# A change to a kernel

A Trainium2 kernel in raw Bass. Each change is traced through the code before it is run; then its result is given, and at the end why.

## The inputs

From the reference program:

~~~python
kernel_name = 'mk_adaln_d1_jaxref_r8_2b9e6b'
~~~

The reference program's inputs, by name, type and shape:

~~~text
L0_attn_x: float32 [16, 512, 128]
L0_attn_ln_g: float32 [128]
L0_attn_ln_b: float32 [128]
L0_attn_Wq: float32 [128, 1024]
L0_attn_Wk: float32 [128, 1024]
L0_attn_Wv: float32 [128, 1024]
L0_attn_Wo: float32 [1024, 128]
L0_ffn_w_gate: float32 [352, 128]
L0_ffn_w_up: float32 [352, 128]
L0_ffn_w_down: float32 [128, 352]
L0_c: float32 [16, 128]
L0_wmod: float32 [128, 768]
~~~

## The kernel

This version passes the check below. Parts that the changes do not touch are left out, as marked.

~~~python
from contextlib import ExitStack
import numpy as np
import concourse.bass as bass
from concourse import mybir
F32 = mybir.dt.float32
I32 = mybir.dt.int32
ALU = mybir.AluOpType
ACT = mybir.ActivationFunctionType
AX_X = mybir.AxisListType.X
P = 128
B = 16
NC = 4
D = 128
# ... lines 14 to 23 left out
FI = 352
QB = 16
NBF = D // QB
NBI = FI // QB
MIDS = (0.25, 0.75, 1.25, 1.75, 2.5, 3.5, 5.0)
STEPS = (0.5, 0.5, 0.5, 0.5, 1.0, 1.0, 2.0)
FI_CHUNKS = [(0, 128), (128, 128), (256, FI - 256)]
GB_N = 4
G = B // GB_N
# ... lines 33 to 35 left out
def wait_apart(eng, sem, count, passed):
    eng.wait_ge(sem, count)
    eng.sem_inc(passed, 1)
class Chain:
    def __init__(self, eng, sem):
        self.eng, self.sem, self.n, self.base = eng, sem, 0, 0
    def inc(self, ins):
        ins.then_inc(self.sem, 1)
        self.n += 1
        return self.n
    def wait(self, n=None):
        self.eng.wait_ge(self.sem, self.base + (self.n if n is None else n))
    def link(self, ins):
        self.inc(ins)
        self.wait()
def make_identity(nc, pool, ident, sem, count, value=1.0):
    nc.gpsimd.memset(ident, 0.0).then_inc(sem, 1)
    pool.wait_ge(sem, count + 1)
    nc.gpsimd.affine_select(out=ident, in_=ident, compare_op=ALU.not_equal, fill=value, base=0,
                            pattern=[[-1, ident.shape[1]]], channel_multiplier=1).then_inc(sem, 1)
def bcast(ap, dim, n):
    a = ap.unsqueeze(dim)
    shape = list(a.shape)
    shape[dim] = n
    return a.to_broadcast(shape)
def token_stats(nc, ch, x, raw, mv, done, passed):
    for t in range(NC):
        ch.inc(nc.vector.bn_stats(raw[:, t], x[:, t]))
    wait_apart(ch.eng, ch.sem, ch.base + ch.n, passed)
    for t in range(NC):
        last = nc.vector.bn_aggr(mv[:, t], raw[:, t:t + 1])
    last.then_inc(done, 1)
def rsqrt_on_pool(nc, pool, rstd, var, nhalf, sem, n):
    nc.gpsimd.tensor_scalar(rstd, var, LN_EPS, None, ALU.add).then_inc(sem, 1)
    pool.wait_ge(sem, n + 1)
    return nc.gpsimd.tensor_tensor(rstd, rstd, nhalf, ALU.pow)
def front_pass(nc, x, ln_g, ln_b, c, wmod, s_mod, s_c, s_xnt, s_base):
    with ExitStack() as ctx:
        sb = lambda name, shape, dt=F32: ctx.enter_context(nc.sbuf_tensor("f_" + name, shape, dt))
        ps = lambda name, shape: ctx.enter_context(nc.psum_tensor("f_" + name, shape, F32))
        sem = lambda name: ctx.enter_context(nc.semaphore("f_" + name))
        ident = sb("ident", [P, P])
        c_sb, c_act, c_t = sb("c", [B, D]), sb("c_act", [B, D]), sb("c_t", [P, B])
        wmod_sb = sb("wmod", [P, NMOD, D])
        mod, mabs, msgn = sb("mod", [B, NMOD, D]), sb("mabs", [B, D]), sb("msgn", [B, D])
        lng, lnb = sb("lng", [P, D]), sb("lnb", [P, D])
        nhalf = sb("nhalf", [P, NC])
        two = lambda name, shape: [sb(f"{name}{s}", shape) for s in range(2)]
        xs, hs, ns = (two(n, [P, GB_N, NC, D]) for n in ("x", "h", "xn"))
        xt, cm, bs = (two(n, [P, GB_N, NC, D]) for n in ("xt", "cm", "base"))
        md = two("md", [P, GB_N, 3, D])
        raw = sb("raw", [P, GB_N, NC, 6])
        mv, rstd, nm = two("mv", [P, GB_N, NC, 2]), two("rstd", [P, GB_N, NC]), two("nm", [P, GB_N, NC])
        p_t = [ps(f"pt{i}", [P, NC, D]) for i in range(2)]
        p_c = [ps(f"pc{i}", [P, NC, D]) for i in range(2)]
        p_m, p_ct = ps("pm", [B, 2, BANK]), ps("pct", [P, B])
# ... lines 92 to 94 left out
        x_in = [sem(f"x_in{s}") for s in range(2)]
        saved = [sem(f"saved{s}") for s in range(2)]
        stat_ok, rstd_ok, nm_ok, hat_ok = (sem(n) for n in ("stat_ok", "rstd_ok", "nm_ok", "hat_ok"))
        pool_chain, dve_chain, passed = sem("pool_chain"), sem("dve_chain"), sem("passed")
        xn_ok, base_ok, mm_ok, evac_ok = (sem(n) for n in ("xn_ok", "base_ok", "mm_ok", "evac_ok"))
        LOADS, STORES = 16 * 2 * GB_N, 16 * 3 * GB_N
        AHEAD, EVAC_AHEAD = 2 * GB_N, 2
        CONSTS = 16 * 4
        with nc.Block() as block:
            @block.sync
            def _(sp):
# ... lines 106 to 112 left out
                def load(g, s):
                    for bb in range(GB_N):
                        b = g * GB_N + bb
                        sp.wait_ge(base_ok, b + 1)
                        sp.dma_start(xs[s][:, bb], x[b].rearrange("(c p) d -> p c d", p=P)).then_inc(x_in[s], 16)
                        sp.dma_start(md[s][:, bb], s_mod[b, 0:3, :].partition_broadcast(P)).then_inc(x_in[s], 16)
                def store(g, s):
                    for bb in range(GB_N):
                        b = g * GB_N + bb
                        sp.wait_ge(evac_ok, b + 1 + EVAC_AHEAD)
                        sp.dma_start(s_xnt[b], xt[s][:, bb]).then_inc(saved[s], 16)
                        sp.dma_start(s_c[b], cm[s][:, bb]).then_inc(saved[s], 16)
                        sp.wait_ge(base_ok, b + 1 + AHEAD)
                        sp.dma_start(s_base[b], bs[s][:, bb]).then_inc(saved[s], 16)
                for s in range(2):
                    load(s, s)
                with sp.Fori(0, G // 2 - 1) as gg:
                    for s in range(2):
                        store(gg * 2 + s, s)
                        load(gg * 2 + (s + 2), s)
                for s in range(2):
                    store(G - 2 + s, s)
# ... lines 135 to 137 left out
            def _(pool):
                make_identity(nc, pool, ident[:], ident_ok, 0)
                nc.gpsimd.memset(nhalf[:], -0.5).then_inc(pool_chain, 1)
                pool.wait_ge(pool_chain, 1)
                with pool.Fori(0, G) as g:
                    for k in range(2):
                        for bb in range(GB_N):
                            n = g * (2 * GB_N) + (k * GB_N + bb)
                            wait_apart(pool, stat_ok, n + 1, passed)
                            rsqrt_on_pool(nc, pool, rstd[k][:, bb], mv[k][:, bb, :, 1], nhalf[:], pool_chain,
                                          n + 1).then_inc(rstd_ok, 1)
            @block.scalar
            def _(act):
# ... lines 151 to 156 left out
                with act.Fori(0, G // 2) as gg:
                    for s in range(2):
                        g = gg * 2 + s
                        for k, (src, dst) in enumerate(((xs[s], hs[s]), (hs[s], ns[s]))):
                            for bb in range(GB_N):
                                act.wait_ge(nm_ok, g * (2 * GB_N) + (k * GB_N + bb + 1))
                                for t in range(NC):
                                    last = nc.scalar.activation(dst[:, bb, t], src[:, bb, t], ACT.Identity,
                                                                bias=nm[k][:, bb, t:t + 1], scale=rstd[k][:, bb, t:t + 1])
# ... lines 166 to 173 left out
            def _(pe):
                pe.wait_ge(ident_ok, 2)
                pe.wait_ge(c_silu, 1)
                nc.tensor.transpose(p_ct[:], c_act[:], ident[0:B, 0:B]).then_inc(c_turned, 1)
# ... lines 178 to 182 left out
                with pe.Fori(0, G // 2) as gg:
# ... lines 184 to 196 left out
            def _(dve):
                ch = Chain(dve, dve_chain)
                dve.sem_inc(base_ok, AHEAD)
                dve.sem_inc(evac_ok, EVAC_AHEAD)
                for s in range(2):
                    dve.sem_inc(saved[s], STORES)
                dve.wait_ge(mod_raw, 1)
                for m in (GA, GB):
                    ch.link(nc.vector.scalar_tensor_tensor(mabs[:], mod[:, m], -1.0, mod[:, m], ALU.mult, ALU.max))
                    ch.link(nc.vector.tensor_scalar(mabs[:], mabs[:], 0.25, None, ALU.max))
                    ch.link(nc.vector.tensor_scalar(msgn[:], mod[:, m], 0.0, 2.0, ALU.is_ge, ALU.mult))
                    ch.link(nc.vector.tensor_scalar(msgn[:], msgn[:], -1.0, None, ALU.add))
                    ch.link(nc.vector.tensor_tensor(mod[:, m], msgn[:], mabs[:], ALU.mult))
                ch.inc(nc.vector.tensor_scalar(mod[:, CA], mod[:, CA], 1.0, None, ALU.add))
                nc.vector.tensor_scalar(mod[:, CB], mod[:, CB], 1.0, None, ALU.add).then_inc(mod_ready, 1)
                first = ch.n
                per_group = GB_N * (2 * NC + 2 + 2)
                with dve.Fori(0, G // 2) as gg:
                    for s in range(2):
                        g = gg * 2 + s
                        if s == 0:
                            ch.base = gg * (2 * per_group)
                            ch.n = first
                        x_, h_, n_, m_ = xs[s], hs[s], ns[s], md[s]
                        dve.wait_ge(x_in[s], gg * LOADS + LOADS)
                        for bb in range(GB_N):
                            token_stats(nc, ch, x_[:, bb], raw[:, bb], mv[0][:, bb], stat_ok, passed)
                        for k in range(2):
                            for bb in range(GB_N):
                                dve.wait_ge(rstd_ok, g * (2 * GB_N) + (k * GB_N + bb + 1))
                                nc.vector.scalar_tensor_tensor(nm[k][:, bb], mv[k][:, bb, :, 0], -1.0, rstd[k][:, bb],
                                                               ALU.mult, ALU.mult).then_inc(nm_ok, 1)
                            for bb in range(GB_N):
                                dve.wait_ge(hat_ok, g * (2 * GB_N) + (k * GB_N + bb + 1))
                                if k == 0:
                                    ch.link(nc.vector.tensor_tensor(h_[:, bb], h_[:, bb], bcast(m_[:, bb, CA], 1, NC), ALU.mult))
                                    ch.link(nc.vector.tensor_tensor(h_[:, bb], h_[:, bb], bcast(m_[:, bb, SA], 1, NC), ALU.add))
                                    token_stats(nc, ch, h_[:, bb], raw[:, bb], mv[1][:, bb], stat_ok, passed)
                                else:
                                    ch.link(nc.vector.tensor_tensor(n_[:, bb], n_[:, bb], bcast(lng[:], 1, NC), ALU.mult))
                                    nc.vector.tensor_tensor(n_[:, bb], n_[:, bb], bcast(lnb[:], 1, NC), ALU.add).then_inc(xn_ok, 1)
                                    if bb == 0:
                                        dve.wait_ge(saved[s], gg * STORES + STORES)
                                    ch.link(nc.vector.tensor_tensor(bs[s][:, bb], h_[:, bb], bcast(m_[:, bb, GA], 1, NC), ALU.mult))
# ... lines 241 to 257 stand in the diff
    amax, scale, inv, err = amax[:, 0:nb], scale[:, 0:nb], inv[:, 0:nb], inv[:, 0:nb]
    mag, acc, t = (x[:, 0:nb * QB].rearrange("p (b k) -> p b k", k=QB) for x in (mag, acc, t))
    ch.link(nc.vector.tensor_reduce(amax, v3, op=ALU.max, axis=AX_X, apply_absolute_value=True))
    ch.link(nc.vector.tensor_scalar(scale, amax, 1.0 / 6.0, None, ALU.mult))
    ch.link(nc.vector.scalar_tensor_tensor(err, scale, -4.0, amax, ALU.mult, ALU.add))
    ch.link(nc.vector.scalar_tensor_tensor(err, scale, -2.0, err, ALU.mult, ALU.add))
    ch.link(nc.vector.scalar_tensor_tensor(scale, err, 1.0 / 6.0, scale, ALU.mult, ALU.add))
    ch.link(nc.vector.tensor_scalar(scale, scale, 1e-12, None, ALU.max))
    ch.link(nc.vector.reciprocal(inv, scale))
    ch.link(nc.vector.tensor_tensor(mag, v3, bcast(inv, 2, QB), ALU.mult))
    ch.link(nc.vector.scalar_tensor_tensor(mag, mag, -1.0, mag, ALU.mult, ALU.max))
    ch.link(nc.vector.tensor_scalar(acc, mag, MIDS[0], STEPS[0], ALU.is_gt, ALU.mult))
    for level, more in zip(MIDS[1:], STEPS[1:]):
        ch.link(nc.vector.tensor_scalar(t, mag, level, more, ALU.is_gt, ALU.mult))
        ch.link(nc.vector.tensor_tensor(acc, acc, t, ALU.add))
    ch.link(nc.vector.tensor_scalar(t, v3, 0.0, 2.0, ALU.is_ge, ALU.mult))
    ch.link(nc.vector.tensor_scalar(t, t, -1.0, None, ALU.add))
    ch.link(nc.vector.tensor_tensor(acc, acc, t, ALU.mult))
    return nc.vector.tensor_tensor(v3, acc, bcast(scale, 2, QB), ALU.mult)
def ffn_pass(nc, s_wgu, s_wdn, s_mod, s_x1, out):
    with ExitStack() as ctx:
        sb = lambda name, shape, dt=F32: ctx.enter_context(nc.sbuf_tensor("m_" + name, shape, dt))
        ps = lambda name, shape: ctx.enter_context(nc.psum_tensor("m_" + name, shape, F32))
        sem = lambda name: ctx.enter_context(nc.semaphore("m_" + name))
        NW = len(FI_CHUNKS)
        ident = sb("ident", [P, P])
        nhalf = sb("nhalf", [P, NC])
# ... lines 285 to 291 stand in the diff
        ht = [sb(f"ht{s}", [P, NC, D]) for s in range(2)]
        sg = [sb(f"sg{s}", [P, NC, FI]) for s in range(2)]
        up = [sb(f"up{s}", [P, NC, FI]) for s in range(2)]
        hh = [sb(f"hh{s}", [P, NC, FI]) for s in range(2)]
        hht = [sb(f"hht{s}", [P, NW, NC, P]) for s in range(2)]
# ... lines 297 to 304 stand in the diff
        p_hht = [ps(f"phht{i}", [P, NC, P]) for i in range(2)]
        p_y = ps("py", [P, NC, D])
        ident_ok, w_dma, w_turned, w_ok = (sem(n) for n in ("ident_ok", "w_dma", "w_turned", "w_ok"))
        x_in = [sem(f"x_in{s}") for s in range(S)]
        saved = [sem(f"saved{s}") for s in range(2)]
        stat_ok, rstd_ok, nm_ok, hat_ok, pool_chain, dve_chain, passed = (
# ... lines 311 to 325 stand in the diff
            def _(sp):
                def load(b, s):
                    sp.dma_start(xs[s][:], s_x1[b]).then_inc(x_in[s], 16)
                    sp.dma_start(md[s][:], s_mod[b, 3:6, :].partition_broadcast(P)).then_inc(x_in[s], 16)
                def store(b, s):
                    sp.wait_ge(y_ok, b + 1)
                    sp.dma_start(out[b].rearrange("(c p) d -> p c d", p=P), ys[s % 2][:]).then_inc(saved[s % 2], 16)
                load(0, 0)
                for i in range(2):
# ... lines 335 to 348 stand in the diff
                    sp.wait_ge(saved[s], 16 * (B // 2 + 1))
            @block.gpsimd
            def _(pool):
# ... lines 352 to 362 stand in the diff
                    act.wait_ge(nm_ok, b + 1)
                    for t in range(NC):
                        last = nc.scalar.activation(hs[s][:, t], xs[s][:, t], ACT.Identity,
                                                    bias=nm[:, s, t:t + 1], scale=rstd[:, s, t:t + 1])
                    last.then_inc(hat_ok, 1)
                def gate_up(b, s):
                    act.wait_ge(ht_mm, b + 1)
                    nc.scalar.activation(ht[s % 2][:], p_ht[:], ACT.Copy).then_inc(ht_ok, 1)
                    if not isinstance(b, int) or b >= 2:
                        act.wait_ge(hh_ok, b - 1)
                    for t in range(NC):
                        act.wait_ge(gate_mm, b * NC + (t + 1))
                        nc.scalar.activation(sg[s % 2][:, t], p_g[t % 2][:, 0:FI], ACT.Silu)
                        nc.scalar.activation(up[s % 2][:, t], p_u[t % 2][:, 0:FI], ACT.Copy).then_inc(up_ok, 1)
                def turned(b, s):
                    for k, (at, n) in enumerate(FI_CHUNKS):
                        act.wait_ge(hht_mm, b * NW + (k + 1))
                        nc.scalar.activation(hht[s % 2][0:n, k], p_hht[(NW * s + k) % 2][0:n], ACT.Copy).then_inc(hht_ok, 1)
                normalise(0, 0)
                normalise(1, 1)
                for i in range(2 * NW):
                    at, n = FI_CHUNKS[i % NW]
                    act.wait_ge(w_turned, i + 1)
                    nc.scalar.activation(w_gu[:, i // NW, at:at + n], p_g[i % 2][:, 0:n], ACT.Copy).then_inc(w_ok, 1)
                for k, (at, n) in enumerate(FI_CHUNKS):
# ... lines 388 to 399 stand in the diff
                pe.wait_ge(ident_ok, 2)
                pe.wait_ge(w_dma, 16 * (2 * NW + 1))
                for i in range(2 * NW):
                    n = FI_CHUNKS[i % NW][1]
                    if i >= 2:
                        pe.wait_ge(w_ok, i - 1)
                    nc.tensor.transpose(p_g[i % 2][:, 0:n], w_in[0:n, i], ident[0:n, 0:n]).then_inc(w_turned, 1)
                for k, (at, n) in enumerate(FI_CHUNKS):
                    pe.wait_ge(w_ok, 2 * NW + k - 1)
                    nc.tensor.transpose(p_g[k % 2][0:n, 0:D], w_in_down[:, at:at + n], ident[:]).then_inc(w_turned, 1)
                pe.wait_ge(w_ok, 3 * NW)
                def gate_up(b, s):
                    pe.wait_ge(hq_ok, b + 1)
                    for t in range(NC):
                        last = nc.tensor.transpose(p_ht[:, t], hs[s][:, t], ident[:])
                    last.then_inc(ht_mm, 1)
                    pe.wait_ge(ht_ok, b + 1)
                    for t in range(NC):
                        if not isinstance(b, int) or b * NC + t >= 2:
                            pe.wait_ge(up_ok, b * NC + (t - 1))
                        nc.tensor.matmul(p_g[t % 2][:, 0:FI], ht[s % 2][:, t], w_gu[:, 0], start=True, stop=True)
                        nc.tensor.matmul(p_u[t % 2][:, 0:FI], ht[s % 2][:, t], w_gu[:, 1], start=True, stop=True).then_inc(gate_mm, 1)
                def down(b, s):
                    pe.wait_ge(hhq_ok, b + 1)
                    for k, (at, n) in enumerate(FI_CHUNKS):
                        if not isinstance(b, int) or b * NW + k >= 2:
                            pe.wait_ge(hht_ok, b * NW + (k - 1))
                        for t in range(NC):
                            last = nc.tensor.transpose(p_hht[(NW * s + k) % 2][0:n, t], hh[s % 2][:, t, at:at + n], ident[:])
                        last.then_inc(hht_mm, 1)
                    pe.wait_ge(hht_ok, b * NW + NW)
                    if not isinstance(b, int) or b >= 1:
                        pe.wait_ge(y_ok, b)
                    for t in range(NC):
                        for k, (at, n) in enumerate(FI_CHUNKS):
# ... lines 435 to 444 stand in the diff
                ch = Chain(dve, dve_chain)
# ... lines 446 to 452 stand in the diff
                    nc.vector.scalar_tensor_tensor(nm[:, s], mv[:, s, :, 0], -1.0, rstd[:, s], ALU.mult, ALU.mult).then_inc(nm_ok, 1)
                def finish(b, s):
                    dve.wait_ge(y_mm, b + 1)
                    dve.wait_ge(saved[s % 2], (b - s % 2) * 8 + 16)
                    ch.link(nc.vector.tensor_tensor(ys[s % 2][:], p_y[:], bcast(md[s][:, 2], 1, NC), ALU.mult))
                    nc.vector.tensor_tensor(ys[s % 2][:], ys[s % 2][:], xs[s][:], ALU.add).then_inc(y_ok, 1)
# ... lines 459 to 500 stand in the diff
RING = 7
class Units:
    def __init__(self, eng, banks, filled, emptied, passed):
        self.eng, self.banks, self.filled, self.emptied, self.passed = eng, banks, filled, emptied, passed
        self.n, self.base = 0, 0
    def fill(self, k=1, apart=False):
        at = [self.banks[(self.n + i) % RING] for i in range(k)]
        self.n += k
        if not (isinstance(self.base, int) and self.n <= RING):
            if apart:
                wait_apart(self.eng, self.emptied, self.base + (self.n - RING), self.passed)
            else:
                self.eng.wait_ge(self.emptied, self.base + (self.n - RING))
        return at if k > 1 else at[0]
    def empty(self):
        bank = self.banks[self.n % RING]
        self.n += 1
        self.eng.wait_ge(self.filled, self.base + self.n)
        return bank
    def mark(self):
        return self.n
    def need(self, mark, apart=False):
        if apart:
            wait_apart(self.eng, self.emptied, self.base + mark, self.passed)
        else:
            self.eng.wait_ge(self.emptied, self.base + mark)
def attention_pass(nc, Wq, Wk, Wv, Wo, w_gate, w_up, w_down, s_mod, s_c, s_xnt, s_base, s_x1, s_wgu, s_wdn):
    with ExitStack() as ctx:
        sb = lambda name, shape, dt=F32: ctx.enter_context(nc.sbuf_tensor("a_" + name, shape, dt))
        sem = lambda name: ctx.enter_context(nc.semaphore("a_" + name))
        ident, decay = sb("ident", [P, P]), sb("decay", [P, P])
        wk, wv = sb("wk", [P, H, DH]), sb("wv", [P, H, DH])
        wvt, wqt = (sb(n, [P, HP, P]) for n in ("wvt", "wqt"))
        wo = sb("wo", [P, HP, D])
        gram = sb("gram", [P, NQ, DH])
        work = sb("work", [P, NQ, DH])
        pair = sb("pair", [P, NQ, DH])
        ck = [pair[:, 32 * i:32 * i + 32, :].rearrange("p (t h) c -> p t (h c)", t=2) for i in range(2)]
        blocks = sb("blocks", [P, 7, HB * HB])
        lead_blocks, zeros, schur_blocks = blocks[:, 0:3:2], blocks[:, 3:6:2], blocks[:, 4:7:2]
        by_rows = lambda x: x.rearrange("p b (r c) -> p b r c", c=HB)
# ... lines 542 to 544 left out
        out_t, out_b = sb("out_t", [P, 2, QB, HB]), sb("out_b", [P, 2, QB, QB])
# ... lines 546 to 551 left out
        ffn_wd = w_rows[:, 2 * NW * D:2 * NW * D + FI]
        fp4_tmp = [w_tmp[:, FI * i:FI * i + FI] for i in range(3)]
        fp4_tmp = [w_tmp[:, 3 * FI + NBI * i:3 * FI + NBI * i + NBI] for i in range(3)] + fp4_tmp
# ... lines 555 to 572 left out
        pool_chain, dve_chain, passed = sem("pool_chain"), sem("dve_chain"), sem("passed")
        def rows(s, half):
            return slice(s * DH, s * DH + DH) if half is None else slice(s * DH + half * HB, s * DH + half * HB + HB)
        class Tensor:
            def __init__(self, pe):
                self.pe, self.u, self.at = pe, Units(pe, banks, filled, emptied, passed), {}
            def done(self, last):
                last.then_inc(filled, 1)
            def weights(self):
                self.pe.wait_ge(w_in, 16 * 4)
                for w in (wk, wv, None):
                    for half in range(2):
# ... lines 585 to 589 left out
                        self.done(last)
            def gram_stage(self, g):
                def load_and_scale(tp):
# ... lines 593 to 595 left out
                    for i in range(2):
                        for half in range(2):
# ... lines 598 to 600 left out
                            self.done(last)
                    self.at["ck", tp] = self.u.mark()
                def project(tp):
                    self.u.need(self.at["ck", tp])
                    for half in range(2):
# ... lines 606 to 611 left out
                        self.done(last)
# ... lines 613 to 623 left out
            def to_problems(self, src, mark):
                self.u.need(mark)
                for jb in range(HB // 4):
# ... lines 627 to 629 left out
                    self.done(last)
            def from_problems(self, first):
                rows_ = blocks[:, first:first + 4].rearrange("p b (r c) -> p (b r) c", c=HB)
                for jb in range(HB // 4):
# ... lines 634 to 637 left out
                    self.done(last)
# ... lines 639 to 691 left out
            def moments(self, src, mark):
                if mark is not None:
                    self.u.need(mark)
                for tb in range(T // 4):
# ... lines 696 to 699 left out
                    self.done(last)
                return self.u.mark()
            def down_to_heads(self, w, src, mark):
                self.u.need(mark)
                for half in range(2):
# ... lines 705 to 710 left out
                    self.done(last)
                return self.u.mark()
            def up_to_model(self, w, src, mark):
                self.u.need(mark)
                for k in range(2):
                    two = self.u.fill(2)
                    for b in range(2):
# ... lines 718 to 722 left out
                        self.done(last)
                return self.u.mark()
            def apply_inverse(self, src, mark, via):
# ... lines 726 to 737 left out
                for k in range(NQ // 32):
# ... lines 739 to 741 left out
                    for half in range(2):
# ... lines 743 to 745 left out
                        self.done(last)
# ... lines 747 to 758 left out
            def turn(self, src):
                for rb in range(R // 4):
# ... lines 761 to 763 left out
                    self.done(last)
                return self.u.mark()
            def output(self, g):
# ... lines 767 to 781 left out
                for buf, mark in ((xc, mp), (xa, m)):
                    self.u.need(mark)
                    for tb in range(T // 4):
# ... lines 785 to 787 left out
                        self.done(last)
                m = self.u.mark()
                for c in range(NC):
# ... lines 791 to 800 left out
                    self.done(last)
                    m = self.u.mark()
                self.u.need(m)
                for bb in range(GB_N):
# ... lines 805 to 808 left out
                    self.done(last)
# ... lines 810 to 812 left out
        class Scalar:
            def __init__(self, act):
                self.act, self.u = act, Units(act, banks, filled, emptied, passed)
            def move(self, out, view, scale=1.0, part=slice(0, P), last=True):
                ins = nc.scalar.activation(out, view, ACT.Copy, scale=scale)
                if last:
                    ins.then_inc(emptied, 1)
            def flag(self, sem_):
                self.act.wait_ge(emptied, self.u.base + self.u.n)
# ... lines 822 to 843 left out
            def to_problems(self, block_, done):
# ... lines 845 to 848 left out
                self.flag(done)
# ... lines 850 to 873 left out
            def assemble(self, g):
                for s in range(2):
                    nc.scalar.activation(pair[rows(s, 0), :, 0:HB], bcast(ident[rows(s, 0), rows(s, 0)], 1, NQ), ACT.Copy)
# ... lines 877 to 891 left out
            def model(self, dst, scale=1.0):
                for k in range(2):
                    for b in range(2):
                        bank = self.u.empty()
                        self.move(dst[:].rearrange("p t (h s r) -> p s h t r", s=2, r=R)[:, b, 4 * k:4 * k + 4],
                                  bank[:].rearrange("p (h t r) -> p h t r", h=4, r=R), scale)
# ... lines 898 to 948 left out
        def walk(e, g, first, last):
# ... lines 950 to 959 left out
        def run(eng, e):
# ... lines 961 to 966 left out
            with eng.Fori(0, G - 1) as g:
                e.u.base = g * UNITS
                walk(e, g, False, False)
            assert e.u.n - start == UNITS and UNITS % RING == 0, e.u.n - start
            e.u.base = (G - 1) * UNITS
# ... lines 972 to 975 left out
        with nc.Block() as block:
            @block.sync
            def _(sp):
# ... lines 979 to 990 left out
                def tail(g):
                    for bb in range(2):
                        load_xnt(g, bb)
                    for bb in range(GB_N):
# ... lines 995 to 998 left out
                        if bb >= 1:
                            store(g, bb - 1)
                        if bb + 2 < GB_N:
                            load_xnt(g, bb + 2)
                    store(g, GB_N - 1)
# ... lines 1004 to 1006 left out
                def store(g, bb):
                    sp.wait_ge(x1_ok, g * GB_N + bb + 2)
                    sp.dma_start(s_x1[g * GB_N + bb], xc[:, NC * bb:NC * bb + NC]).then_inc(saved, 16)
# ... lines 1010 to 1017 left out
                for i, (buf, at, n) in enumerate(ffn_w):
                    sp.dma_start(s_wgu[i // NW, at:at + n, :], buf[0:n]).then_inc(ffn_w_saved, 16)
                sp.dma_start(s_wdn, ffn_wd).then_inc(ffn_w_saved, 16)
                with sp.Fori(0, G - 2) as g:
                    load_c(g + 1, range(2, GB_N))
                    load_c(g + 2, range(2))
                    tail(g)
                    load_cc(g + 1)
                load_c(G - 1, range(2, GB_N))
                tail(G - 2)
                load_cc(G - 1)
                tail(G - 1)
                sp.wait_ge(saved, 16 * B + 16 * GB_N)
                sp.wait_ge(ffn_w_saved, 16 * (2 * NW + 1))
            @block.gpsimd
            def _(pool):
# ... lines 1034 to 1037 left out
                with pool.Fori(0, G) as g:
                    for bb in range(GB_N):
# ... lines 1040 to 1042 left out
                        nc.gpsimd.tensor_tensor(y, y, ga[:].to_broadcast([P, NC, D]), ALU.mult).then_inc(pool_chain, 1)
                        pool.wait_ge(pool_chain, b + 1)
                        nc.gpsimd.tensor_tensor(y, y, base_in[:], ALU.add).then_inc(x1_ok, 1)
            @block.scalar
            def _(act):
                run(act, Scalar(act))
            @block.tensor
            def _(pe):
# ... lines 1051 to 1053 left out
            def _(dve):
                ch = Chain(dve, dve_chain)
                V = nc.vector
# ... lines 1057 to 1061 left out
                def invert(block_, done):
                    m = by_rows(block_)
                    h = HB // 2
                    ch.link(V.tensor_scalar(block_[:, :, 0:HB * HB:HB + 1],
                                            block_[:, :, 0:HB * HB:HB + 1], RIDGE_EPS, None, ALU.add))
                    for j in range(HB):
                        ch.inc(V.reciprocal(piv[:], m[:, :, j, j]))
                        if j:
                            write_back(m, j - 1)
                        ch.wait()
                        if j < h:
                            ch.link(V.tensor_tensor(scaled[:], m[:, :, j], bcast(piv[:], 2, HB), ALU.mult))
                        else:
                            ch.inc(V.tensor_tensor(scaled[:, :, 0:h], m[:, :, 0:h, j], bcast(piv[:], 2, h), ALU.mult))
                            ch.link(V.tensor_tensor(scaled[:, :, h:HB], m[:, :, j, h:HB], bcast(piv[:], 2, h), ALU.mult))
                        row_up, row_dn = (m[:, :, j, 0:h] if j < h else m[:, :, 0:h, j]), m[:, :, j, h:HB]
                        up = ch.inc(V.tensor_tensor(out_t[:], bcast(row_up, 3, HB), bcast(scaled[:], 2, h), ALU.mult))
                        dn = ch.inc(V.tensor_tensor(out_b[:], bcast(row_dn, 3, h), bcast(scaled[:, :, h:HB], 2, h), ALU.mult))
                        ch.wait(up if j >= h else dn)
                        up = ch.inc(V.tensor_tensor(m[:, :, 0:h], m[:, :, 0:h], out_t[:], ALU.subtract))
                        ch.wait(dn)
                        ch.inc(V.tensor_tensor(m[:, :, h:HB, h:HB], m[:, :, h:HB, h:HB], out_b[:], ALU.subtract))
                        ch.link(V.tensor_scalar(scaled[:, :, j], piv[:], -1.0, None, ALU.mult))
                    write_back(m, HB - 1)
                    ch.wait()
                    V.tensor_copy(m[:, :, h:HB, 0:h], m[:, :, 0:h, h:HB].rearrange("p s r c -> p s c r")).then_inc(done, 1)
                def write_back(m, j):
                    h = HB // 2
                    kept, end = (0, h) if j < h else (h, HB)
                    ch.inc(V.tensor_copy(m[:, :, j, kept:HB], scaled[:, :, kept:HB]))
                    if j:
                        ch.inc(V.tensor_copy(m[:, :, 0:j, j], scaled[:, :, 0:j]))
                    if j + 1 < end:
                        ch.inc(V.tensor_copy(m[:, :, j + 1:end, j], scaled[:, :, j + 1:end]))
# ... lines 1096 to 1101 left out
                def orthogonalise(g):
                    dve.wait_ge(basis_in, g + 1)
                    for k in range(R):
                        u = basis[:, k]
                        sq = prod[:, 0:2 * DH].rearrange("p (s d) -> p s d", s=2)
                        ch.link(V.tensor_tensor(sq, u, u, ALU.mult))
                        ch.link(V.tensor_reduce(norm[:], sq, op=ALU.add, axis=AX_X))
                        ch.link(V.tensor_scalar(norm[:], norm[:], 1e-30, None, ALU.max))
                        ch.link(V.reciprocal(dinv[:, :, k], norm[:]))
                        n = R - 1 - k
                        if n:
                            rest = basis[:, k + 1:]
                            pr = prod[:, 0:n * 2 * DH].rearrange("p (n s d) -> p n s d", s=2, d=DH)
                            ch.link(V.tensor_tensor(wvec[:], u, bcast(dinv[:, :, k], 2, DH), ALU.mult))
                            ch.link(V.tensor_tensor(pr.rearrange("p n s d -> p n (s d)"), rest.rearrange("p n s d -> p n (s d)"),
                                                    bcast(wvec[:].rearrange("p s d -> p (s d)"), 1, n), ALU.mult))
                            ch.link(V.tensor_reduce(dots[:, 0:n], pr, op=ALU.add, axis=AX_X))
                            for s in range(2):
                                ch.inc(V.tensor_tensor(pr[:, :, s], bcast(dots[:, 0:n, s], 2, DH), bcast(u[:, s], 1, n), ALU.mult))
                            ch.wait()
                            ch.link(V.tensor_tensor(rest, rest, pr, ALU.subtract))
                    dve.sem_inc(basis_out, 1)
                    dve.wait_ge(basis_used, g + 1)
                    for s in range(2):
                        last = V.tensor_tensor(basis[:, :, s], basis[:, :, s], bcast(dinv[:, s], 2, DH), ALU.mult)
                    last.then_inc(basis_out, 1)
                V.memset(zeros, 0.0)
                dve.wait_ge(ident_ok, 2)
                for s in range(2):
                    last = V.tensor_copy(work[rows(s, 1), :, 0:HB], bcast(ident[rows(s, 1), rows(s, 1)], 1, NQ))
                last.then_inc(units_ok, 1)
                dve.wait_ge(ffn_w_in, 16 * (2 * NW + 1))
                for buf, at, n in ffn_w[:4]:
                    ch.link(fp4_weights(nc, ch, buf, n, NBF, fp4_tmp))
                lead(0)
                for buf, at, n in ffn_w[4:]:
                    ch.link(fp4_weights(nc, ch, buf, n, NBF, fp4_tmp))
                ch.link(fp4_weights(nc, ch, ffn_wd, P, NBI, fp4_tmp))
                dve.sem_inc(ffn_w_ok, 1)
                first = ch.n
                with dve.Fori(0, G - 1) as g:
                    ch.base, ch.n = g * LINKS, first
# ... lines 1144 to 1146 left out
                    made = ch.n - first
                assert made == LINKS, made
                ch.base, ch.n = (G - 1) * LINKS, first
                schur(G - 1)
                orthogonalise(G - 1)
def build(nc, x, ln_g, ln_b, Wq, Wk, Wv, Wo, w_gate, w_up, w_down, c, wmod, out):
    scratch = lambda name, shape: nc.dram_tensor(name, shape, F32).ap()
    s_mod = scratch("s_mod", (B, NMOD, D))
    s_c, s_xnt, s_base, s_x1 = (scratch(n, (B, P, NC, D)) for n in ("s_c", "s_xnt", "s_base", "s_x1"))
    s_wgu, s_wdn = scratch("s_wgu", (2, FI, D)), scratch("s_wdn", (D, FI))
# ... lines 1157 to 1161 left out
def kernel(**inputs):
# ... lines 1163 to 1166 left out
    for name in _INS:
        a = np.ascontiguousarray(inputs[name])
        arrays[f"in_{name}"] = a
        args.append(nc.dram_tensor(f"in_{name}", a.shape, mybir.dt.from_np(a.dtype), kind="ExternalInput").ap())
    out = nc.dram_tensor("out_x", (B, NC * P, D), F32, kind="ExternalOutput").ap()
# ... lines 1172 to 1174 left out
~~~

## The check

Each version is built for the chip and then run in the instruction-level simulator with its race detector on. The run must end, and the outputs must be finite and agree with the reference within bounds. A version can fail by a data race, a semaphore race, a deadlock, NaN or inf, wrong values, a read of memory that it has not written, or a refusal by the build. The simulator fills memory that was never written with NaN and refuses most reads of bytes that still belong to an earlier tile.

## Change 1, to the kernel above

~~~diff
--- before.py
+++ after.py
@@ -241,17 +241,25 @@
                                     nc.vector.tensor_tensor(bs[s][:, bb], bs[s][:, bb], x_[:, bb], ALU.add).then_inc(base_ok, 1)
                     made = ch.n - first
                 assert made == 2 * (GB_N * (2 * NC + 2 + 2)), made
-def fp4_blocks(nc, ch, v, amax, scale, inv, step):
-    nb = v.shape[1]
-    ch.link(nc.vector.tensor_reduce(amax, v, op=ALU.max, axis=AX_X, apply_absolute_value=True))
-    ch.link(nc.vector.tensor_scalar(scale, amax, 1.0 / 6.0, 1e-12, ALU.mult, ALU.max))
-    ch.link(nc.vector.reciprocal(inv, scale))
-    ch.link(nc.vector.tensor_tensor(v, v, bcast(inv, 2, QB), ALU.mult))
-    ch.link(nc.vector.tensor_scalar(step.bitcast(I32), v.bitcast(I32), 0x7F800000, None, ALU.bitwise_and))
-    ch.link(nc.vector.tensor_scalar(step, step, 1.0, 1.5 * 2.0 ** 22, ALU.max, ALU.mult))
-    ch.link(nc.vector.tensor_tensor(v, v, step, ALU.add))
-    ch.link(nc.vector.tensor_tensor(v, v, step, ALU.subtract))
-    return nc.vector.tensor_tensor(v, v, bcast(scale, 2, QB), ALU.mult)
+def fp4_blocks(nc, ch, jobs):
+    last = {}
+    def each(instruction, first=False):
+        for k, job in enumerate(jobs):
+            if not first:
+                ch.wait(last[k])
+            last[k] = ch.inc(instruction(*job[:5]))
+    V = nc.vector
+    each(lambda v, amax, scale, inv, step: V.tensor_reduce(amax, v, op=ALU.max, axis=AX_X, apply_absolute_value=True), first=True)
+    each(lambda v, amax, scale, inv, step: V.tensor_scalar(scale, amax, 1.0 / 6.0, 1e-12, ALU.mult, ALU.max))
+    each(lambda v, amax, scale, inv, step: V.reciprocal(inv, scale))
+    each(lambda v, amax, scale, inv, step: V.tensor_tensor(v, v, bcast(inv, 2, QB), ALU.mult))
+    each(lambda v, amax, scale, inv, step: V.tensor_scalar(step.bitcast(I32), v.bitcast(I32), 0x7F800000, None, ALU.bitwise_and))
+    each(lambda v, amax, scale, inv, step: V.tensor_scalar(step, step, 1.0, 1.5 * 2.0 ** 22, ALU.max, ALU.mult))
+    each(lambda v, amax, scale, inv, step: V.tensor_tensor(v, v, step, ALU.add))
+    each(lambda v, amax, scale, inv, step: V.tensor_tensor(v, v, step, ALU.subtract))
+    for k, (v, amax, scale, inv, step, done) in enumerate(jobs):
+        ch.wait(last[k])
+        V.tensor_tensor(v, v, bcast(scale, 2, QB), ALU.mult).then_inc(done, 1)
 def fp4_weights(nc, ch, v, rows, nb, tmp):
     v3 = v[0:rows].rearrange("p (b k) -> p b k", k=QB)
     amax, scale, inv, mag, acc, t = (x[0:rows] for x in tmp)
@@ -285,7 +293,7 @@
         w_in, w_in_down = sb("w_in", [P, 2 * NW, D]), sb("w_in_down", [P, FI])
         w_gu = sb("w_gu", [P, 2, FI])
         w_dn = sb("w_dn", [P, NW, D])
-        S = 4
+        S = 6
         xs = [sb(f"x{s}", [P, NC, D]) for s in range(S)]
         md = [sb(f"md{s}", [P, 3, D]) for s in range(S)]
         hs = [sb(f"h{s}", [P, NC, D]) for s in range(S)]
@@ -297,8 +305,8 @@
         ys = [sb(f"y{s}", [P, NC, D]) for s in range(2)]
         raw = sb("raw", [P, S, NC, 6])
         mv, rstd, nm = sb("mv", [P, S, NC, 2]), sb("rstd", [P, S, NC]), sb("nm", [P, S, NC])
-        amax, scale, inv = (sb(n, [P, NC * NBI]) for n in ("amax", "scale", "inv"))
-        step = sb("step", [P, NC * FI])
+        q_h, q_hh = ([sb(f"{n}_{w}", [P, NC * w // QB]) for n in ("amax", "scale", "inv")] + [sb(f"step_{w}", [P, NC * w])]
+                     for w in (D, FI))
         p_ht = ps("pht", [P, NC, D])
         p_g = [ps(f"pg{i}", [P, BANK]) for i in range(2)]
         p_u = [ps(f"pu{i}", [P, BANK]) for i in range(2)]
@@ -311,15 +319,16 @@
             sem(n) for n in ("stat_ok", "rstd_ok", "nm_ok", "hat_ok", "pool_chain", "dve_chain", "passed"))
         hq_ok, ht_mm, ht_ok, gate_mm, up_ok, hh_ok, hhq_ok, hht_mm, hht_ok, y_mm, y_ok = (
             sem(n) for n in ("hq_ok", "ht_mm", "ht_ok", "gate_mm", "up_ok", "hh_ok", "hhq_ok", "hht_mm", "hht_ok", "y_mm", "y_ok"))
+        AHEAD = 3
+        LOOPS = (B - 1 - AHEAD) // S
         def batches(eng, step_):
-            tail = S - 1
             step_(0, 0)
-            with eng.Fori(0, (B - 1 - tail) // S) as k:
+            with eng.Fori(0, LOOPS) as k:
                 for i in range(S):
                     step_(k * S + (i + 1), (i + 1) % S)
-            for b in range(B - tail, B):
+            for b in range(1 + LOOPS * S, B):
                 step_(b, b % S)
-        def upto(b, s, ahead):
+        def exists(b, ahead):
             return not isinstance(b, int) or b + ahead < B
         with nc.Block() as block:
             @block.sync
@@ -335,14 +344,14 @@
                     for k, (at, n) in enumerate(FI_CHUNKS):
                         sp.dma_start(w_in[0:n, NW * i + k], s_wgu[i, at:at + n, :]).then_inc(w_dma, 16)
                 sp.dma_start(w_in_down[:], s_wdn).then_inc(w_dma, 16)
-                for s in range(1, S):
+                for s in range(1, AHEAD + 1):
                     load(s, s)
                 def step_(b, s):
                     if isinstance(b, int) and b == 0:
                         return
                     store(b - 1, (s - 1) % S)
-                    if upto(b, s, S - 1):
-                        load(b + (S - 1), (s - 1) % S)
+                    if exists(b, AHEAD):
+                        load(b + AHEAD, (s + AHEAD) % S)
                 batches(sp, step_)
                 store(B - 1, (B - 1) % S)
                 for s in range(2):
@@ -352,11 +361,10 @@
                 make_identity(nc, pool, ident[:], ident_ok, 0)
                 nc.gpsimd.memset(nhalf[:], -0.5).then_inc(pool_chain, 1)
                 pool.wait_ge(pool_chain, 1)
-                with pool.Fori(0, B // S) as bg:
-                    for s in range(S):
-                        b = bg * S + s
-                        wait_apart(pool, stat_ok, b + 1, passed)
-                        rsqrt_on_pool(nc, pool, rstd[:, s], mv[:, s, :, 1], nhalf[:], pool_chain, b + 1).then_inc(rstd_ok, 1)
+                def step_(b, s):
+                    wait_apart(pool, stat_ok, b + 1, passed)
+                    rsqrt_on_pool(nc, pool, rstd[:, s], mv[:, s, :, 1], nhalf[:], pool_chain, b + 1).then_inc(rstd_ok, 1)
+                batches(pool, step_)
             @block.scalar
             def _(act):
                 def normalise(b, s):
@@ -388,12 +396,14 @@
                     act.wait_ge(w_turned, 2 * NW + k + 1)
                     nc.scalar.activation(w_dn[0:n, k], p_g[k % 2][0:n, 0:D], ACT.Copy).then_inc(w_ok, 1)
                 gate_up(0, 0)
+                normalise(2, 2)
+                gate_up(1, 1)
                 def step_(b, s):
-                    if upto(b, s, 1):
-                        gate_up(b + 1, (s + 1) % S)
-                    if upto(b, s, 2):
-                        normalise(b + 2, (s + 2) % S)
+                    if exists(b, 3):
+                        normalise(b + 3, (s + 3) % S)
                     turned(b, s)
+                    if exists(b, 2):
+                        gate_up(b + 2, (s + 2) % S)
                 batches(act, step_)
             @block.tensor
             def _(pe):
@@ -435,10 +445,11 @@
                             last = nc.tensor.matmul(p_y[:, t], hht[s % 2][0:n, k, t], w_dn[0:n, k], start=(k == 0), stop=(k == NW - 1))
                     last.then_inc(y_mm, 1)
                 gate_up(0, 0)
+                gate_up(1, 1)
                 def step_(b, s):
-                    if upto(b, s, 1):
-                        gate_up(b + 1, (s + 1) % S)
                     down(b, s)
+                    if exists(b, 2):
+                        gate_up(b + 2, (s + 2) % S)
                 batches(pe, step_)
             @block.vector
             def _(dve):
@@ -446,7 +457,7 @@
                 for s in range(2):
                     dve.sem_inc(saved[s], 16)
                 def stats(b, s):
-                    dve.wait_ge(x_in[s], (b - s) * (32 // S) + 32)
+                    dve.wait_ge(x_in[s], in_slot(b, s) * 32)
                     token_stats(nc, ch, xs[s], raw[:, s], mv[:, s], stat_ok, passed)
                 def neg_mean(b, s):
                     dve.wait_ge(rstd_ok, b + 1)
@@ -459,42 +470,48 @@
                 def modulate(b, s):
                     dve.wait_ge(hat_ok, b + 1)
                     ch.link(nc.vector.tensor_tensor(hs[s][:], hs[s][:], bcast(md[s][:, 1], 1, NC), ALU.mult))
-                    ch.link(nc.vector.tensor_tensor(hs[s][:], hs[s][:], bcast(md[s][:, 0], 1, NC), ALU.add))
-                    n = NC * NBF
-                    fp4_blocks(nc, ch, hs[s][:].rearrange("p t (b k) -> p (t b) k", k=QB), amax[:, 0:n], scale[:, 0:n], inv[:, 0:n],
-                               step[:, 0:n * QB].rearrange("p (b k) -> p b k", k=QB)).then_inc(hq_ok, 1)
+                    return ch.inc(nc.vector.tensor_tensor(hs[s][:], hs[s][:], bcast(md[s][:, 0], 1, NC), ALU.add))
                 def combine(b, s):
                     dve.wait_ge(up_ok, b * NC + NC)
                     nc.vector.tensor_tensor(hh[s % 2][:], sg[s % 2][:], up[s % 2][:], ALU.mult).then_inc(hh_ok, 1)
                     dve.wait_ge(hh_ok, b + 1)
-                    n = NC * NBI
-                    fp4_blocks(nc, ch, hh[s % 2][:].rearrange("p t (b k) -> p (t b) k", k=QB), amax[:, 0:n], scale[:, 0:n], inv[:, 0:n],
-                               step[:, 0:n * QB].rearrange("p (b k) -> p b k", k=QB)).then_inc(hhq_ok, 1)
+                def job(v, scratch, done):
+                    blocks_ = lambda x: x.rearrange("p (b k) -> p b k", k=QB)
+                    return (v.rearrange("p t (b k) -> p (t b) k", k=QB), *(x[:] for x in scratch[:3]), blocks_(scratch[3][:]), done)
+                STEP_LINKS = NC + 2 + 2 * 8 + 1
                 def step_(b, s):
-                    if upto(b, s, 2):
-                        stats(b + 2, (s + 2) % S)
-                    if upto(b, s, 1):
-                        modulate(b + 1, (s + 1) % S)
-                    if upto(b, s, 2):
-                        neg_mean(b + 2, (s + 2) % S)
+                    if exists(b, 3):
+                        stats(b + 3, (s + 3) % S)
+                    if exists(b, 2):
+                        made_h = modulate(b + 2, (s + 2) % S)
+                    combine(b, s)
+                    if exists(b, 2):
+                        ch.wait(made_h)
+                        fp4_blocks(nc, ch, [job(hh[s % 2][:], q_hh, hhq_ok), job(hs[(s + 2) % S][:], q_h, hq_ok)])
+                    else:
+                        fp4_blocks(nc, ch, [job(hh[s % 2][:], q_hh, hhq_ok)])
+                    if exists(b, 3):
+                        neg_mean(b + 3, (s + 3) % S)
                     if not isinstance(b, int) or b >= 1:
                         finish(b - 1, (s - 1) % S)
-                    combine(b, s)
-                for b in range(2):
+                def in_slot(b, s):
+                    return b // S + 1 if isinstance(b, int) else slot_turns(s)
+                for b in range(3):
                     stats(b, b)
                     neg_mean(b, b)
-                modulate(0, 0)
+                for b in range(2):
+                    ch.wait(modulate(b, b))
+                    fp4_blocks(nc, ch, [job(hs[b][:], q_h, hq_ok)])
                 step_(0, 0)
-                STEP_LINKS = NC + 10 + 1 + 8
                 first = ch.n
-                loops = (B - 1 - (S - 1)) // S
-                with dve.Fori(0, loops) as k:
+                with dve.Fori(0, LOOPS) as k:
                     ch.base, ch.n = k * (S * STEP_LINKS), first
                     for i in range(S):
+                        slot_turns = lambda s, i=i: k + ((i + 4) // S + 1)
                         step_(k * S + (i + 1), (i + 1) % S)
                     assert ch.n - first == S * STEP_LINKS, ch.n - first
-                ch.base, ch.n = loops * (S * STEP_LINKS), first
-                for b in range(B - (S - 1), B):
+                ch.base, ch.n = LOOPS * (S * STEP_LINKS), first
+                for b in range(1 + LOOPS * S, B):
                     step_(b, b % S)
                 finish(B - 1, (B - 1) % S)
 NQ = T * HP
~~~

### Trace

**Step 1. The diff, hunk by hunk.**
- `fp4_blocks` takes a list of jobs, interleaves their instructions through `ch.wait(last[k])`, and puts each job's last op on its own `done`.
- `S` goes from 4 to 6, which affects `xs`, `md`, `hs`, `raw`, `mv`, `rstd`, `nm` and `x_in`.
- Scratch is split into `q_h` (width 128) and `q_hh` (width 352).
- `AHEAD = 3` and `LOOPS = (B - 1 - AHEAD) // S` are new, `batches` is rewritten, and `upto` becomes `exists`.
- SP preloads slots 1..`AHEAD`, then loads `b + AHEAD`.
- Pool walks its batches through `batches`.
- ScalarE runs `normalise(b+3)`, `turned(b)`, `gate_up(b+2)`. TensorE runs `down(b)`, `gate_up(b+2)`.
- - VectorE: `stats` waits on `in_slot(b, s) * 32`, `step_` is reordered and reaches three batches ahead, and the expression for `STEP_LINKS` is rewritten.

**Step 2. Space.** Each extra slot costs 2048 (`xs`) + 1536 (`md`) + 2048 (`hs`) = 5632 bytes per partition, so two cost 11264, plus a few hundred for the statistics. `q_h` adds 3·128 + 2048 = 2432, while `q_hh` matches the old scratch. The pass totals near 110 KiB of the roughly 208 KiB that the Trainium skill's SBUF page calls usable on trn2. PSUM tensors are untouched.

**Step 3. Batch coverage.** `LOOPS` = (16 − 1 − 3)//6 = 2. `batches` gives b = 0, then 1..12 in the loop, then 13, 14, 15 from `range(1 + LOOPS * S, B)`. In the loop b + 3 is at most 15, so a symbolic `exists` returning true is right. In the tail, `exists(13, 3)` is false and `exists(13, 2)` is true. Coverage is complete.

**Step 4. Chain counts.** One full step makes 4 `bn_stats` incs, 2 in `modulate`, 8 in each of two jobs, and 1 in `finish`: 23. `STEP_LINKS` = 4 + 2 + 16 + 1 = 23, so the build's assertion holds. In `each`, job k waits for its own previous instruction by `ch.wait(last[k])`. `made_h` is awaited before the hs job. The order of `modulate` before quantising is kept by `ch.wait(made_h)`.

**Step 5. Slot turns.** In trip k with index i, `stats(b+3)` concerns batch 6k + i + 4. Its use number is k + (i+4)//6 + 1, which is what the lambda returns. For b = 1 (k = 0, i = 0), batch 4 in slot 4 gives 1, so the wait is `x_in[4] >= 32`. Integer calls give b//6 + 1. The values agree with 32 per load.

**Step 6. Pool.** `stat_ok` is awaited at b + 1. The memset brings `pool_chain` to 1 and each batch's first op adds 1, so `n + 1` = b + 2 is right for every b.

**Step 7. Buffer reuse in the slots.** Load b + 3 lands in the slot of batch b − 3. It follows `store(b-1)`, whose `sp.wait_ge(y_ok, b)` requires `finish(b-1)`, later than every use of batch b − 3. Overwriting is therefore safe. The price is that each load is gated on a `finish`, which raises a question: does VectorE need that load before it runs that `finish`?

**Step 8. SP by hand.** Before the steps, SP issues `load(0,0)`, the weight loads, then `load(1,1)`, `load(2,2)`, `load(3,3)`. `step_(0, 0)` returns at once. `step_(1, 1)` runs `store(0, 0)`, whose first line is `sp.wait_ge(y_ok, b + 1)`, that is `y_ok >= 1`. Only after that comes `load(b + AHEAD, (s + AHEAD) % S)` = `load(4, 4)`. Nothing earlier in SP loads batch 4.

**Step 9. VectorE by hand.** The prologue runs `stats` and `neg_mean` for 0, 1, 2, then `modulate` and a quantise job for 0 and 1. `step_(0, 0)` runs `stats(3)`, which is preloaded, then `modulate(2)`, `combine(0)`, both jobs and `neg_mean(3)`. It skips `finish`, because b is the integer 0.

Then `step_(1, 1)` in the loop's first trip begins with `stats(4, 4)`: `dve.wait_ge(x_in[4], 32)`. `finish(0, 0)`, which ends in `.then_inc(y_ok, 1)`, is the last call of this same step.

**Step 10. Can anything else release either wait?** `x_in[4]` is incremented only by the two DMAs of a load into slot 4, and the first such load is batch 4. `y_ok` is incremented only in `finish`; the VectorE prologue's `sem_inc` calls concern `saved`, not `y_ok`. The other engines only read it: TensorE's `down` waits on `y_ok`. The waits of each stream are issued in program order, so SP cannot issue `load(4)` past its `y_ok` wait, nor can VectorE reach `finish(0)` past its `x_in[4]` wait. The cycle is closed: `stats(4)` → `load(4)` → `y_ok >= 1` → `finish(0)` → `stats(4)`.

**Step 11. Whether the old order had the same cycle.** The old `step_` at b called `stats(b+2)`, while SP loaded b + 3 in its step b. Batch b + 2 had been loaded in SP's step b − 1, gated on `finish(b-2)` from VectorE's step b − 1. That was one step of slack. The new `stats(b+3)` with an unchanged distance of 3 in SP consumes that slack.

**Step 12. Remaining engines up to the stall.** TensorE's `gate_up(0)` and `gate_up(1)` need `hq_ok` 1 and 2, from the prologue. `down(0)` needs `hhq_ok` 1, from VectorE's step 0. ScalarE's `normalise(3)` needs `nm_ok` 4, from `neg_mean(3)`. `turned(0)` and `gate_up(2)` follow: `hh_ok >= 1` is met by `combine(0)`, and `hq_ok` 3 by step 0's second job. These proceed, so `y_mm` can reach 1, but VectorE never gets to its wait on it. The parity of the two-deep buffers holds because S = 6 is even. The quantise scratch is separate per job, so interleaving does not mix `amax` or `step`.

**Step 13. Weighing.** No new operand form, space excess or unordered access was found ahead of the stall. The cycle between SP and VectorE depends on no timing and is met at batch step 1 on every schedule. The forecast is a hang in the third pass, with VectorE waiting on `x_in[4]` and SP on `y_ok`.

Verdict before the run: it deadlocks (chance of passing: 3 in 100).

### Result

The version deadlocked.

~~~text
DeadlockException: Deadlock detected!
simulate(): machine quiescent with 13 timeline(s) still parked — deadlock:
  Core 0: DVE waits for SP, SP waits for DVE.
  The program has branches, so an instruction said to be still to come may never run.
  Core 0: DVE is stuck at I-14667 (BNStats, kernel.py:63): m_x_in4 (Sem163) is 0 and must be >= 32. SP I-13283 (DMACopy, kernel.py:337) would add 16, but comes 3 instructions after I-15493, where SP is stuck; 1 more instruction would add to it.
  Core 0: SP is stuck at I-15493 (FusedRegOps, just before kernel.py:341): m_y_ok (Sem184) is 0 and must be >= 1. DVE I-14785 (TensorTensor
~~~

## Trying a fix

Step 10 of the trace already found this cycle. DVE at I-14667 is `stats(4)`, with `m_x_in4` at 0 of 32; SP at I-15493 is `store(0)`, with `m_y_ok` at 0 of 1. The load needs only batch b - 3 finished, so it can precede that store.

~~~diff
--- before.py
+++ after.py
@@ -350,7 +350,7 @@
                     if isinstance(b, int) and b == 0:
                         return
-                    store(b - 1, (s - 1) % S)
                     if exists(b, AHEAD):
                         load(b + AHEAD, (s + AHEAD) % S)
+                    store(b - 1, (s - 1) % S)
                 batches(sp, step_)
                 store(B - 1, (B - 1) % S)
~~~

SP now issues `load(b + 3)` behind only `store(b - 2)`, whose wait `y_ok >= b - 1` is met in VectorE's step b - 1. That count also covers `finish(b - 3)`, the last reader of the slot of `xs` and `md`, so no race is expected. Batches 4 and 5 enter fresh slots. Counts and space do not change. The remaining risk is a fault later in the pass that the hang hid. Chance of passing: 89 in 100.

The patched version passed the check.

The run confirms that the order of `store` and `load` in SP's step was the fault and that the chain counts and slot turns hold to the end; the patched version was not run on a chip. The patch cures the fault with a single hunk and takes back no line of what the change set out to do. The three-batch reach, six slots and paired quantising stay; a store is merely issued behind a load.

## Why change 1 failed

The rule comes from the code: a wait that stands ahead of a producer's load must be met by an increment that does not itself depend on the consumer's passing its wait for that load. The old order met it by one step of lookahead, as step 11 shows.

In the patched order, SP reaches `load(4)` with no wait on `y_ok` ahead of it, and from b = 2 on it reaches `load(b + AHEAD, (s + AHEAD) % S)` once `finish(b - 2)` has run, in VectorE's step b − 1. The Trainium skill's architecture page gives each engine its own instruction stream, synchronised only through semaphores, so change 1 without the patch would hang on a chip too (inferred, not run).

The trace in hindsight. The forecast before the change was run was right. Steps 8 to 10 decided it: SP by hand, VectorE by hand, then the test for any other increment.

The recounted figures hold: `LOOPS` is 2, `STEP_LINKS` is 4 + 2 + 16 + 1 = 23, and two slots cost 11264 bytes.

The result confirms that the build accepted the space and the chain assertion. Since the patched version leaves slot turns, scratch and counts as they were, its pass supports the closings of steps 3 to 6 in the simulator. It does change the load order of step 7: a load now waits for `finish(b - 2)` in place of `finish(b - 1)`. That looser order passed, and it still covers `finish(b - 3)`, so the overwrite that step 7 calls safe is supported too. The deciding steps rest on no left-out line.

To carry over. When a consumer's lookahead grows, compare it with the producer's load distance and with any wait ahead of that load: run the first step where the load is not preloaded, and check that the awaited increment does not come behind the consumer's wait for that load, whether in the same step or a later one, or through another engine.
